# Compressed interaction network over gathered embeddings with an MLP tower

A Trainium2 kernel in raw Bass, and a series of changes to it. Each change is traced through the code, then its result is given.

The kernel works through 16 periods of 64 batch rows. Pool gathers embedding rows into `emb`, PE turns them into `spread`, Scalar copies them into `field`, and SP lists the fields in DRAM and reads them back as `rows` and `mates`. Vector and Pool form the products of each interaction layer in `prod` and `prod0`, PE contracts them into `acc0` and `acc`, and Scalar applies the ReLU. Pool halves the layer outputs in `zin12` and `zin3`, Vector adds the last pairs into `za` and `zc`, Scalar copies `zc` into `zb`, and PE and Scalar run the MLP tower on groups of periods. Counting semaphores order every hand-over between engines and every reuse of a buffer whose contents another engine reads.

## The inputs

The reference program's inputs, by name, type and shape:

~~~text
dense_ctx: float32 [1024, 16]
ids: int32 [1024, 32]
tbl_0: float32 [1250, 16]
tbl_1: float32 [125000, 16]
tbl_2: float32 [1000, 16]
tbl_3: float32 [125000, 16]
tbl_4: float32 [1000, 16]
tbl_5: float32 [12500, 16]
tbl_6: float32 [1250, 16]
tbl_7: float32 [1000, 16]
tbl_8: float32 [1000, 16]
tbl_9: float32 [125000, 16]
tbl_10: float32 [1000, 16]
tbl_11: float32 [1000, 16]
tbl_12: float32 [1250, 16]
tbl_13: float32 [125000, 16]
tbl_14: float32 [1000, 16]
tbl_15: float32 [12500, 16]
tbl_16: float32 [125000, 16]
tbl_17: float32 [1000, 16]
tbl_18: float32 [1250, 16]
tbl_19: float32 [125000, 16]
tbl_20: float32 [12500, 16]
tbl_21: float32 [1000, 16]
tbl_22: float32 [1250, 16]
tbl_23: float32 [12500, 16]
tbl_24: float32 [12500, 16]
tbl_25: float32 [125000, 16]
tbl_26: float32 [1000, 16]
tbl_27: float32 [1000, 16]
tbl_28: float32 [1000, 16]
tbl_29: float32 [1250, 16]
tbl_30: float32 [12500, 16]
tbl_31: float32 [12500, 16]
W_top1: float32 [208, 512]
b_top1: float32 [512]
W_top2: float32 [512, 256]
b_top2: float32 [256]
W_top3: float32 [256, 1]
L0_rec_W0: float32 [32, 32, 64]
L0_rec_W1: float32 [32, 64, 64]
L0_rec_W2: float32 [32, 64, 64]
~~~

## The kernel

This version passes the check below.

~~~python
import concourse.bass as bass
from concourse import mybir
from contextlib import ExitStack
COPIES = "CCCCDABDABDABDABCDABCDABCDABCD"
LIST_PARTS = ((0, 16, 0, 5, 3, 4), (0, 16, 1, 16, 4, 4), (0, 16, 0, 18, 4, 3), (0, 8, 1, 0, 1, 4), (8, 8, 1, 4, 3, 4))
LAYER0_TILES = (0, 1, 2, 3, 4)
MATES = 104
def field_of(copy):
    return 8 * "ABCD".index(COPIES[copy // 8]) + copy % 8
def cin_tower_kernel(nc, dense_t, ids, table, first_row, w_top1, b_top1, w_top2, b_top2, w_top3,
                     w0_in, w0_swapped_in, w1_in, w2_in, y_out):
    fp32, i32 = mybir.dt.float32, mybir.dt.int32
    ALU, ACT = mybir.AluOpType, mybir.ActivationFunctionType
    P = 128
    _, PERIODS, GATHERS = ids.shape
    FIELDS = len(first_row)
    EMB = table.shape[1]
    HID = w1_in.shape[2]
    CTX, BATCH = dense_t.shape
    TOP1, TOP2 = w_top1.shape[1], w_top2.shape[1]
    BT = BATCH // PERIODS
    HALF = 512
    PART = HALF // 2
    N = 2 * HALF
    DH = EMB // 2
    QUAD = P // FIELDS
    PAIR = 2
    EMBS = 2
    TILES = FIELDS // QUAD
    STEPS = 2 * TILES
    UNITS = 2
    QUADS = TILES // UNITS
    SUBS = 2 * PERIODS
    L0 = len(LAYER0_TILES)
    RING0 = 5
    GROUPS = [(0, 4), (4, 4)]
    FIRST = [(0, 2), (2, 2), (4, 1), (5, 3)]
    BUFFERS = 3
    LISTS = 3
    RING = 5
    YV, FIELD = 96, 96
    LENGTH = 8 * len(COPIES)
    LAST = PERIODS - 1
    def streams(j):
        if j == 0:
            return [(1, 0), (1, 1)]
        if j == SUBS - 1:
            return [(2, j - 1), (2, j)]
        return [(1, j + 1), (2, j - 1)]
    def slot_of(layer, s):
        return max(s - 1, 0) if layer == 1 else min(s + 1, SUBS - 1)
    def vector_units(j):
        a, b = streams(j)
        if 1 <= j < SUBS - 1:
            a, b = b, a
        if j == 1:
            return [(*stream, half, u) for half in range(2) for stream in (a, b) for u in range(UNITS)]
        if j == SUBS - 1:
            return [(*stream, half, u) for stream in (a, b) for half in range(2) for u in range(UNITS)]
        return [(*stream, half, u) for half in range(2) for u in range(UNITS) for stream in (a, b)]
    MADE = [unit for j in range(SUBS) for unit in vector_units(j)]
    def made(layer, s, half, u):
        return MADE.index((layer, s, half, u)) + 1
    def pairs_of(j, half, u):
        return 2 * UNITS * j + UNITS * half + u + 1
    def taken(layer, s, half, u):
        j = slot_of(layer, s)
        return pairs_of(j, half, u) if j < SUBS - 1 else made(layer, s, half, u) - pairs_of(j, 0, 0) + 1
    FIELDS_AT = {(0, 3): 2}
    SUM0 = {}
    for q in range(3, PERIODS):
        FIELDS_AT[2 * q - 5, 3] = q
    for q in range(2, PERIODS):
        SUM0[2 * q - 2, 0] = [(k, q) for k in range(3)]
        SUM0[2 * q - 2, 1] = [(k, q) for k in range(3, L0)]
    STRETCH = GATHERS // 4
    def stretches(q):
        if q < 2:
            return [(0, GATHERS, 0)]
        if q == 2:
            return [(0, 9, 0), (9, 4, pairs_of(0, 0, 0)), (13, 3, pairs_of(0, 0, 1))]
        if q == 3:
            return [(0, 5, pairs_of(0, 1, 0)), (5, 5, pairs_of(0, 1, 1))]
        return [(0, 5, 0), (5, 5, pairs_of(2, 1, 0)), (10, 6, pairs_of(3, 0, 0))]
    Y_FIRST = 13
    TOWER = [(0, 4), (4, 4), (8, 4), (12, 2), (14, 2)]
    TOWER_AT = {(11, 1): (0, 0), (13, 1): (0, 1), (15, 1): (0, 2), (17, 1): (0, 3),
                (19, 1): (1, 0), (21, 1): (1, 1), (23, 1): (1, 2), (25, 1): (1, 3),
                (27, 1): (2, 0), (29, 0): (2, 1), (29, 2): (2, 2), (30, 0): (2, 3),
                (30, 1): (3, 0), (31, 0): (3, 1)}
    def top1_stages(g):
        return 2 if TOWER[g][1] == 4 else 1
    def stages(g):
        return top1_stages(g) + 2
    def stages_before(g):
        return sum(stages(a) for a in range(g))
    def on_vector(q):
        return q < 2
    def made_before(q, k, vector):
        return sum(on_vector(a) == vector for a in range(q + 1) for b in range(L0) if (a, b) < (q, k))
    def slot(q, t):
        return q % BUFFERS * TILES + t
    def wait_for(eng, sem, value):
        if value > 0:
            eng.wait_ge(sem, value)
    with ExitStack() as ctx:
        def sb(name, shape, dt=fp32):
            return ctx.enter_context(nc.sbuf_tensor(name, shape, dt))
        def ps(name, shape):
            return ctx.enter_context(nc.psum_tensor(name, shape, fp32))
        def sem(name):
            return ctx.enter_context(nc.semaphore(name))
        w0 = sb("w0", [P, L0, HID])
        w1 = sb("w1", [P, STEPS, HID])
        w2 = sb("w2", [P, STEPS, HID])
        t1a = sb("t1a", [P, TOP1])
        t1b_yv = sb("t1b_yv", [P, TOP1])
        t1b, yv = t1b_yv[0:HID + CTX, :], t1b_yv[YV:YV + 1, :]
        t2 = sb("t2", [P, TOP1 // P, TOP2])
        t3 = sb("t3", [P, TOP2 // P])
        b1 = sb("b1", [P, TOP1 // P])
        b2 = sb("b2", [P, TOP2 // P])
        ident = sb("ident", [P, P])
        idx = sb("idx", [P, PERIODS, GATHERS], i32)
        emb = [sb(f"emb{n}", [P, GATHERS * EMB]) for n in range(EMBS)]
        rows = sb("rows", [P, BUFFERS * TILES, N])
        mates = sb("mates", [P, N])
        prod0 = sb("prod0", [P, RING0, N])
        prod = sb("prod", [P, RING, QUADS, HALF])
        base = prod0[:, 0, 0:GATHERS].bitcast(i32)
        zin12 = [sb(f"zin12{n}", [P, N]) for n in range(2)]
        zin3 = sb("zin3", [P, N])
        za = sb("za", [P, BATCH])
        zb_field = sb("zb_field", [P, N])
        zb, field = zb_field[0:HID + CTX, :], zb_field[FIELD:FIELD + FIELDS, :]
        zc = [sb(f"zc{n}", [P, BT]) for n in range(2)]
        h1 = sb("h1", [P, TOP1 // P, 4 * BT])
        h2 = sb("h2", [P, TOP2 // P, 4 * BT])
        w3_row, b2_row = mates[:, 0:TOP2], mates[0:1, TOP2:2 * TOP2]
        ones, y_last = mates[0:1, HALF:HALF + P], mates[:, HALF + P:HALF + P + 1]
        w0_swapped = h1[:, :, :].rearrange("p m b -> p (m b)")[:, 0:L0 * HID].rearrange("p (t k) -> p t k", k=HID)
        x1 = [ps(f"x1{n}", [P, HALF]) for n in "ab"]
        x2 = [ps(f"x2{n}", [P, HALF]) for n in "ab"]
        acc = [ps(f"acc{n}", [P, HALF]) for n in "ab"]
        acc0 = ps("acc0", [P, HALF])
        spread = ps("spread", [P, HALF])
        tower = spread
        top2_last, y_row = acc[1], x1[1][0:1, 0:P]
        field_dram = nc.dram_tensor("field_dram", [LISTS, LENGTH, N], fp32, kind="Internal").ap()
        s_w0, s_w0sum, s_w12 = sem("s_w0"), sem("s_w0sum"), sem("s_w12")
        s_top, s_ctx = sem("s_top"), sem("s_ctx")
        s_idx, s_base, s_at = sem("s_idx"), sem("s_base"), sem("s_at")
        s_ident0, s_ident = sem("s_ident0"), sem("s_ident")
        s_gather = [sem(f"s_gather{n}") for n in range(EMBS)]
        s_turned, s_field, s_listed = sem("s_turned"), sem("s_field"), sem("s_listed")
        s_mates = sem("s_mates")
        s_rows = [sem(f"s_rows{g}") for g in range(len(GROUPS))]
        s_first = [sem(f"s_first{t}") for t in range(len(FIRST))]
        s_prod0v, s_prod0p = sem("s_prod0v"), sem("s_prod0p")
        s_prod, s_used = sem("s_prod"), sem("s_used")
        s_l0 = sem("s_l0")
        s_x1 = [sem(f"s_x1{n}") for n in "ab"]
        s_x2 = [sem(f"s_x2{n}") for n in "ab"]
        s_z1, s_z2, s_z3 = sem("s_z1"), sem("s_z2"), sem("s_z3")
        s_eight, s_four, s_half12, s_half3 = sem("s_eight"), sem("s_four"), sem("s_half12"), sem("s_half3")
        s_za, s_zb, s_zc = sem("s_za"), sem("s_zb"), sem("s_zc")
        s_tower, s_act, s_y = sem("s_tower"), sem("s_act"), sem("s_y")
        s_wide, s_ones, s_z3v = sem("s_wide"), sem("s_ones"), sem("s_z3v")
        s_last1, s_last_h1, s_last2 = sem("s_last1"), sem("s_last_h1"), sem("s_last2")
        s_last3, s_last_row, s_last_y = sem("s_last3"), sem("s_last_row"), sem("s_last_y")
        def tower_cols(g):
            first, count = TOWER[g]
            return slice(first * BT, (first + count) * BT)
        def y_of(g):
            at = tower_cols(g).start % TOP1
            return yv[:, at:at + TOWER[g][1] * BT]
        def third(p):
            upper = p % 2 if p < LAST - 1 else LAST - p
            return slice(upper * HID, (upper + 1) * HID)
        def sums_alone(s):
            return acc0 if s % 2 else acc[1]
        def last_group(g):
            return g == len(TOWER) - 1
        def top1_sums(g, j):
            width = TOWER[g][1] * BT
            return (x1[0], acc[0], *x2)[j][:, 0:width] if last_group(g) else tower[:, j * width:(j + 1) * width]
        def x_of(layer, s):
            return x2 if (layer, s) == (1, 1) else x1 if layer == 1 or s == SUBS - 1 else x2
        block = ctx.enter_context(nc.Block())
        @block.sync
        def _(sp):
            def list_fields(q):
                sp.wait_ge(s_field, q + 1)
                if q >= LISTS:
                    sp.wait_ge(s_prod, made(1, 2 * (q - LISTS), 0, UNITS - 1))
                for j, count, half, first, step, times in LIST_PARTS:
                    to = bass.AP(field_dram.tensor, (q % LISTS * LENGTH + first * 8) * N,
                                 [[HALF, 2 * count], [step * 8 * N, times], [1, HALF]])
                    part = bass.AP(zb_field[:, :].tensor, (FIELD + 2 * j) * N + half * HALF,
                                   [[N, 2 * count], [0, times], [1, HALF]])
                    sp.dma_start(to, part).then_inc(s_listed, 16)
                sp.wait_ge(s_listed, (q + 1) * len(LIST_PARTS) * 16)
            def mates_in(q):
                wait_for(sp, s_prod0v, made_before(q, 0, True))
                wait_for(sp, s_prod0p, made_before(q, 0, False))
                part = bass.AP(field_dram.tensor, (q % LISTS * LENGTH + MATES) * N, [[N, P], [1, N]])
                sp.dma_start(mates[:, :], part).then_inc(s_mates, 16)
            def spread_rows(q, t, count, done):
                part = bass.AP(field_dram.tensor, (q % LISTS * LENGTH + t) * N, [[N, P], [1, count * N]])
                to = slot(q, t)
                sp.dma_start(rows[:, to:to + count, :], part).then_inc(done, 16)
            def rows_in(q, g):
                t, count = GROUPS[g]
                if q >= BUFFERS:
                    sp.wait_ge(s_prod, made(2, 2 * (q - BUFFERS) + 1, 1, g))
                wait_for(sp, s_rows[g], (q - 1) * 16)
                spread_rows(q, t, count, s_rows[g])
            def y_send(g):
                if last_group(g):
                    sp.wait_ge(s_last_y, 1)
                else:
                    sp.wait_ge(s_act, stages_before(g + 1))
                sp.dma_start(y_out[tower_cols(g), :].rearrange("b o -> o b"), y_of(g)).then_inc(s_y, 16)
            sp.dma_start(idx[:, :, :], ids).then_inc(s_idx, 16)
            sp.dma_start(w0[:, :, :], w0_in).then_inc(s_w0, 16)
            sp.dma_start(w0_swapped, w0_swapped_in).then_inc(s_w0, 16)
            for w, w_in in ((w1, w1_in), (w2, w2_in)):
                sp.dma_start(w[:, :, :], w_in).then_inc(s_w12, 16)
            sp.dma_start(t1a[:, :], w_top1[0:P, :]).then_inc(s_top, 16)
            sp.dma_start(t1b[:, :], w_top1[P:, :]).then_inc(s_top, 16)
            sp.dma_start(t2[:, :, :], w_top2.rearrange("(t p) n -> p t n", p=P)).then_inc(s_top, 16)
            sp.dma_start(t3[:, :], w_top3.rearrange("(t p) o -> p (t o)", p=P),
                         allow_slow_non_contiguous=True).then_inc(s_top, 16)
            sp.dma_start(b1[:, :], b_top1.rearrange("(t p) -> p t", p=P),
                         allow_slow_non_contiguous=True).then_inc(s_top, 16)
            sp.dma_start(b2[:, :], b_top2.rearrange("(t p) -> p t", p=P),
                         allow_slow_non_contiguous=True).then_inc(s_top, 16)
            sp.dma_start(zb[HID:HID + CTX, :], dense_t).then_inc(s_ctx, 16)
            list_fields(0)
            mates_in(0)
            for g, (t, count) in enumerate(FIRST):
                spread_rows(0, t, count, s_first[g])
            for q in range(1, PERIODS):
                list_fields(q)
                mates_in(q)
                for g in range(len(GROUPS)):
                    rows_in(q, g)
                if q == Y_FIRST:
                    y_send(0)
                    sp.wait_ge(s_y, 16)
            sp.wait_ge(s_prod0p, (PERIODS - 2) * L0)
            sp.dma_start(w3_row, bass.AP(w_top3.tensor, w_top3.offset, [[0, P], [1, TOP2]])).then_inc(s_wide, 16)
            sp.dma_start(b2_row, b_top2.rearrange("(o n) -> o n", o=1)).then_inc(s_wide, 16)
            y_send(1)
            sp.wait_ge(s_y, 32)
            for g in range(2, len(TOWER)):
                y_send(g)
            sp.wait_ge(s_y, len(TOWER) * 16)
        @block.gpsimd
        def _(pool):
            nc.gpsimd.memset(ident[:, :], 0.0).then_inc(s_ident0, 1)
            pool.wait_ge(s_ident0, 1)
            nc.gpsimd.affine_select(out=ident[:, :], in_=ident[:, :], compare_op=ALU.not_equal, fill=1.0,
                                    base=0, pattern=[[-1, P]], channel_multiplier=1).then_inc(s_ident, 1)
            def gather(q, first, count):
                if q >= PERIODS:
                    return
                if first == 0:
                    wait_for(pool, s_turned, q - EMBS + 1)
                for j in range(first, first + count):
                    pool.indirect_dma_start(
                        out=emb[q % EMBS][:, j * EMB:(j + 1) * EMB], out_offset=None, in_=table,
                        in_offset=bass.IndirectOffsetOnAxis(ap=idx[:, q, j:j + 1], axis=0)
                    ).then_inc(s_gather[q % EMBS], 16)
            def gather_early(q):
                for first, count, pairs in stretches(q):
                    wait_for(pool, s_used, pairs)
                    gather(q, first, count)
            def product0(q, k):
                t = LAYER0_TILES[k]
                if k == 0:
                    pool.wait_ge(s_mates, (q + 1) * 16)
                for g, (start, _) in enumerate(GROUPS):
                    if t == start:
                        pool.wait_ge(s_rows[g], q * 16)
                wait_for(pool, s_l0, q * L0 + k - RING0 + 1)
                nc.gpsimd.tensor_tensor(prod0[:, (q * L0 + k) % RING0, :], rows[:, slot(q, t), :], mates[:, :],
                                        ALU.mult).then_inc(s_prod0p, 1)
            def add_halves(z, n, done):
                by_d = z.rearrange("k (b d) -> k b d", d=EMB)
                nc.gpsimd.tensor_tensor(by_d[:, :, 0:DH], by_d[:, :, 0:DH], by_d[:, :, DH:EMB], ALU.add).then_inc(s_eight, 1)
                pool.wait_ge(s_eight, n)
                nc.gpsimd.tensor_tensor(by_d[:, :, 0:QUAD], by_d[:, :, 0:QUAD], by_d[:, :, QUAD:DH], ALU.add).then_inc(s_four, 1)
                pool.wait_ge(s_four, n)
                nc.gpsimd.tensor_tensor(by_d[:, :, 0:PAIR], by_d[:, :, 0:PAIR], by_d[:, :, PAIR:QUAD], ALU.add).then_inc(done, 1)
            def halve12(p):
                pool.wait_ge(s_z1, p + 1)
                pool.wait_ge(s_z2, 2 * p + 2)
                add_halves(zin12[p % 2][:, :], p + p // 2 + 1, s_half12)
            def halve3(p):
                pool.wait_ge(s_z3, 2 * p + 2)
                if p == LAST - 1:
                    pool.wait_ge(s_half12, PERIODS)
                    add_halves(zin3[third(p), :], PERIODS + p // 2 + 1, s_half3)
                else:
                    add_halves(zin3[:, :], p + p // 2 + 2, s_half3)
            pool.wait_ge(s_at, 1)
            gather_early(0)
            pool.wait_ge(s_turned, 1)
            gather_early(1)
            pool.wait_ge(s_l0, L0)
            gather_early(2)
            gather_early(3)
            halve12(0)
            gather(3, 10, 2)
            gather(3, 3 * STRETCH, STRETCH)
            for k in range(L0):
                product0(2, k)
            gather_early(4)
            for q in range(3, PERIODS):
                for k in range(3):
                    product0(q, k)
                gather(q + 2, 0, STRETCH)
                for k in range(3, L0):
                    product0(q, k)
                gather(q + 2, STRETCH, STRETCH)
                halve12(q - 2)
                gather(q + 2, 2 * STRETCH, STRETCH)
                if q % 2 == 1:
                    halve3(q - 2)
                gather(q + 2, 3 * STRETCH, STRETCH)
            halve12(LAST - 1)
            pool.wait_ge(s_prod0p, (PERIODS - 2) * L0)
            nc.gpsimd.memset(ones, 1.0).then_inc(s_ones, 1)
            halve12(LAST)
            halve3(LAST - 1)
        @block.vector
        def _(dve):
            for f, row in enumerate(first_row):
                part = slice(f // GATHERS * BT, (f // GATHERS + 1) * BT)
                last = nc.vector.memset(base[part, f % GATHERS:f % GATHERS + 1], row)
            last.then_inc(s_base, 1)
            dve.wait_ge(s_base, 1)
            dve.wait_ge(s_idx, 16)
            base_row = base.rearrange("q (o j) -> q o j", o=1).to_broadcast([P, PERIODS, GATHERS])
            nc.vector.tensor_tensor(idx[:, :, :], idx[:, :, :], base_row, ALU.add).then_inc(s_at, 1)
            dve.wait_ge(s_w0, 32)
            nc.vector.tensor_tensor(w0[:, :, :], w0[:, :, :], w0_swapped, ALU.add).then_inc(s_w0sum, 1)
            def rows_wait(q, t):
                if q == 0:
                    for g, (start, _) in enumerate(FIRST):
                        if t == start:
                            dve.wait_ge(s_first[g], 16)
                else:
                    for g, (start, _) in enumerate(GROUPS):
                        if t == start:
                            dve.wait_ge(s_rows[g], q * 16)
            def product0(q, k):
                t = LAYER0_TILES[k]
                if k == 0:
                    dve.wait_ge(s_mates, (q + 1) * 16)
                rows_wait(q, t)
                wait_for(dve, s_l0, q * L0 + k - RING0 + 1)
                nc.vector.tensor_tensor(prod0[:, (q * L0 + k) % RING0, :], rows[:, slot(q, t), :], mates[:, :],
                                        ALU.mult).then_inc(s_prod0v, 1)
            def outer(layer, s, half, u):
                n = made(layer, s, half, u) - 1
                q, c = s // 2, s % 2
                if (layer, half, c) == (1, 0, 0):
                    for t in range(QUADS * u, QUADS * (u + 1)):
                        rows_wait(q, t)
                if u == 0:
                    dve.wait_ge((s_x1 if layer == 1 else s_x2)[half], s + 1)
                if n >= RING:
                    dve.wait_ge(s_used, taken(*MADE[n - RING]))
                at = slot(q, QUADS * u)
                parts = 2 if n == len(MADE) - 1 else 1
                count = QUADS // parts
                xs = x_of(layer, s)[half][:, :].rearrange("q (o n) -> q o n", o=1).to_broadcast([P, count, HALF])
                for t in range(0, QUADS, count):
                    nc.vector.tensor_tensor(prod[:, n % RING, t:t + count, :],
                                            rows[:, at + t:at + t + count, c * HALF:(c + 1) * HALF], xs,
                                            ALU.mult).then_inc(s_prod, 1)
            def sum_d(to, z, count, done):
                nc.vector.tensor_reduce(to[:, :], z[:, :].rearrange("k (b d) -> k b d", d=EMB)[:, :, 0:count],
                                        mybir.AxisListType.X, ALU.add).then_inc(done, 1)
            def sum12(p):
                dve.wait_ge(s_half12, p + 1)
                sum_d(za[:, p * BT:(p + 1) * BT], zin12[p % 2], PAIR, s_za)
            def sum3(p):
                if p < LAST:
                    dve.wait_ge(s_half3, (p + 1) // 2 if p < LAST - 1 else PERIODS // 2)
                if p < LAST - 1:
                    wait_for(dve, s_zb, p - 3)
                    sum_d(zc[p // 2 % 2], zin3, PAIR, s_zc)
                elif p == LAST - 1:
                    wait_for(dve, s_zb, p - 2)
                    sum_d(zc[p // 2 % 2][third(p), :], zin3[third(p), :], PAIR, s_zc)
                else:
                    s, by_d = 2 * p + 1, zin3[third(p), :].rearrange("k (b d) -> k d b", d=EMB)
                    dve.wait_ge(s_used, taken(2, s, 1, UNITS - 1))
                    nc.vector.tensor_scalar_max(by_d[:, DH:DH + DH // 2, :],
                                                sums_alone(s)[0:HID, 0:PART].rearrange("k (d b) -> k d b", b=BT),
                                                0.0).then_inc(s_z3v, 1)
                    dve.wait_ge(s_z3, 2 * p + 2)
                    dve.wait_ge(s_z3v, 1)
                    sum_d(zb[0:HID, p * BT:(p + 1) * BT], zin3[third(p), :], EMB, s_zb)
            for k in range(L0):
                product0(0, k)
            for j in range(SUBS):
                for i, unit in enumerate(vector_units(j)):
                    outer(*unit)
                    if j % 2 == 1:
                        if i == 2 and j > 1:
                            sum12(j // 2 - 1)
                        if i == 5 and j == SUBS - 1:
                            sum12(LAST)
                        if i == 6 and j > 1 and (j % 4 == 1 or j == SUBS - 1):
                            sum3(j // 2 - 1)
                if j == 0:
                    for k in range(L0):
                        product0(1, k)
            sum3(LAST)
            dve.wait_ge(s_wide, 32)
            dve.wait_ge(s_last2, 1)
            nc.vector.scalar_tensor_tensor(w3_row, top2_last[:, 0:TOP2], 0.0, w3_row, ALU.max, ALU.mult,
                                           accum_out=y_last).then_inc(s_last3, 1)
        @block.tensor
        def _(pe):
            def turn_fields(q, towers):
                wait_for(pe, s_field, q)
                wait_for(pe, s_act, towers)
                pe.wait_ge(s_gather[q % EMBS], (q // EMBS + 1) * GATHERS * 16)
                by_d = emb[q % EMBS][:, :].rearrange("b (n d) -> b d n", d=DH)
                for d in range(DH):
                    part = slice(d % QUAD * FIELDS, (d % QUAD + 1) * FIELDS)
                    mm = nc.tensor.matmul(spread[part, d // QUAD * P:(d // QUAD + 1) * P], by_d[:, d, :], ident[:, :],
                                          start=True, stop=True)
                mm.then_inc(s_turned, 1)
            def contract(to, w, operand, first, last):
                for c in range(2):
                    mm = nc.tensor.matmul(to[c * HID:(c + 1) * HID, :], w, operand[:, c * HALF:(c + 1) * HALF],
                                          start=first, stop=last)
                return mm
            def keep_busy(to, times):
                for _ in range(times):
                    nc.tensor.matmul(to, w1[:, 0:2, :].rearrange("p s k -> p (s k)"),
                                     w2[:, 0:TILES, :].rearrange("p s k -> p (s k)"), start=True, stop=True)
            def layer0(k, q):
                if on_vector(q):
                    pe.wait_ge(s_prod0v, made_before(q, k, True) + 1)
                else:
                    pe.wait_ge(s_prod0p, made_before(q, k, False) + 1)
                if k == 0:
                    wait_for(pe, s_x1[1], 2 * q)
                    wait_for(pe, s_z1, q)
                contract(acc0, w0[:, k, :], prod0[:, (q * L0 + k) % RING0, :], k == 0, k == L0 - 1).then_inc(s_l0, 1)
            def outer(j, half, u):
                units = [(*stream, half, u) for stream in streams(j)]
                pe.wait_ge(s_prod, max(made(*unit) for unit in units))
                if (half, u) == (0, 0) and j >= 2:
                    pe.wait_ge(s_x2[1], j)
                for i in range(QUADS):
                    step = half * TILES + QUADS * u + i
                    for side, (layer, s, _, _) in enumerate(units):
                        mm = nc.tensor.matmul(acc[j % 2][side * HID:(side + 1) * HID, :],
                                              (w1 if layer == 1 else w2)[:, step, :],
                                              prod[:, (made(layer, s, half, u) - 1) % RING, i, :],
                                              start=(step == 0), stop=(step == STEPS - 1))
                mm.then_inc(s_used, 1)
            def outer_alone(s, half, u):
                n = made(2, s, half, u) - 1
                pe.wait_ge(s_prod, n + 1)
                if (half, u) == (0, 0):
                    if s % 2 == 0:
                        pe.wait_ge(s_x2[1], SUBS - 1)
                    else:
                        pe.wait_ge(s_z1, PERIODS)
                for i in range(QUADS):
                    step = half * TILES + QUADS * u + i
                    if n == len(MADE) - 1 and i == QUADS // 2:
                        pe.wait_ge(s_prod, n + 2)
                    for c in range(2):
                        mm = nc.tensor.matmul(sums_alone(s)[c * HID:(c + 1) * HID, 0:PART],
                                              w2[:, step, :], prod[:, n % RING, i, c * PART:(c + 1) * PART],
                                              start=(step == 0), stop=(step == STEPS - 1))
                mm.then_inc(s_used, 1)
            def tower_step(g, stage, fields):
                first, count = TOWER[g]
                width = count * BT
                cols = tower_cols(g)
                parts = TOP1 // P // top1_stages(g)
                wait_for(pe, s_act, stages_before(g) + stage)
                pe.wait_ge(s_field, fields)
                if stage < top1_stages(g):
                    m = [slice((parts * stage + j) * P, (parts * stage + j + 1) * P) for j in range(parts)]
                    pe.wait_ge(s_za, first + count)
                    pe.wait_ge(s_zb, first + count)
                    for j in range(parts):
                        nc.tensor.matmul(top1_sums(g, j), t1a[:, m[j]], za[:, cols], start=True, stop=False)
                        mm = nc.tensor.matmul(top1_sums(g, j), t1b[:, m[j]], zb[:, cols], start=False, stop=True)
                elif stage == top1_stages(g):
                    for j in range(TOP2 // P):
                        for k in range(TOP1 // P):
                            mm = nc.tensor.matmul(tower[:, j * width:(j + 1) * width], t2[:, k, j * P:(j + 1) * P],
                                                  h1[:, k, 0:width], start=(k == 0), stop=(k == TOP1 // P - 1))
                else:
                    for k in range(TOP2 // P):
                        mm = nc.tensor.matmul(tower[0:1, 0:width], t3[:, k:k + 1], h2[:, k, 0:width],
                                              start=(k == 0), stop=(k == TOP2 // P - 1))
                mm.then_inc(s_tower, 1)
            def last_tower(g, fields):
                first, count = TOWER[g]
                cols = tower_cols(g)
                m = [slice(j * P, (j + 1) * P) for j in range(TOP1 // P)]
                pe.wait_ge(s_za, first + count)
                pe.wait_ge(s_z2, SUBS)
                pe.wait_ge(s_z3, SUBS - 2)
                for j in range(TOP1 // P):
                    nc.tensor.matmul(top1_sums(g, j), t1a[:, m[j]], za[:, cols], start=True, stop=False)
                pe.wait_ge(s_z3, SUBS - 1)
                pe.wait_ge(s_wide, 32)
                pe.wait_ge(s_ones, 1)
                nc.tensor.matmul(top2_last[:, 0:TOP2], ones, b2_row, start=True, stop=False)
                pe.wait_ge(s_zb, first + count)
                for j in range(TOP1 // P):
                    nc.tensor.matmul(top1_sums(g, j), t1b[:, m[j]], zb[:, cols], start=False,
                                     stop=True).then_inc(s_last1, 1)
                for k in range(TOP1 // P):
                    pe.wait_ge(s_last_h1, k + 1)
                    mm = nc.tensor.matmul(top2_last[:, 0:TOP2], h1[:, k, 0:count * BT], t2[:, k, :], start=False,
                                          stop=(k == TOP1 // P - 1))
                mm.then_inc(s_last2, 1)
                tower_step(g - 1, 2, fields)
                pe.wait_ge(s_last3, 1)
                nc.tensor.matmul(y_row, y_last, ident[:, :], start=True, stop=True).then_inc(s_last_row, 1)
            pe.wait_ge(s_ident, 1)
            turn_fields(0, 0)
            pe.wait_ge(s_w12, 32)
            pe.wait_ge(s_listed, len(LIST_PARTS) * 16)
            keep_busy(acc[1][:, :], 5)
            pe.wait_ge(s_w0sum, 1)
            for k in range(L0):
                layer0(k, 0)
            turn_fields(1, 0)
            keep_busy(acc[1][:, :], 5)
            pe.wait_ge(s_top, 6 * 16)
            pe.wait_ge(s_ctx, 16)
            towers, turned = 0, 2
            for j in range(SUBS):
                for i in range(2 * UNITS if j < SUBS - 1 else 4 * UNITS):
                    if j < SUBS - 1:
                        outer(j, i // UNITS, i % UNITS)
                    else:
                        outer_alone(*vector_units(j)[i][1:])
                    if (j, i) == (0, 2 * UNITS - 1):
                        for k in range(L0):
                            layer0(k, 1)
                    if (j, i) in TOWER_AT:
                        g, stage = TOWER_AT[j, i]
                        tower_step(g, stage, turned)
                        towers += 1
                    if (j, i) in FIELDS_AT:
                        turn_fields(FIELDS_AT[j, i], towers)
                        turned += 1
                    if (j, i) == (0, 2 * UNITS - 1):
                        keep_busy(acc[1][:, :], 5)
                    if (j, i) == (1, UNITS - 1):
                        pe.wait_ge(s_field, turned)
                        keep_busy(spread[:, :], 3)
                    for k, q in SUM0.get((j, i), []):
                        layer0(k, q)
            last_tower(len(TOWER) - 1, turned)
        @block.scalar
        def _(act):
            def fields_out(q):
                act.wait_ge(s_turned, q + 1)
                wait_for(act, s_listed, q * len(LIST_PARTS) * 16)
                by_d = field[:, :].rearrange("n (f g d b) -> n d g f b", f=2, g=DH // QUAD, b=BT)
                turned = spread[:, 0:2 * P].rearrange("q (g f b) -> q g f b", f=2, b=BT)
                for d in range(QUAD):
                    last = nc.scalar.activation(by_d[:, d, :, :, :], turned[d * FIELDS:(d + 1) * FIELDS, :, :, :], ACT.Copy)
                last.then_inc(s_field, 1)
            def relu_twice(to, src, done):
                for h in range(2):
                    last = nc.scalar.activation(to[h * HID:(h + 1) * HID, :], src, ACT.Relu)
                last.then_inc(done, 1)
            def relu_changed_over(to, src, done):
                for block in range(P // FIELDS):
                    of = (block + 1) % 2 * FIELDS
                    last = nc.scalar.activation(to[block * FIELDS:(block + 1) * FIELDS, :], src[of:of + FIELDS, :],
                                                ACT.Relu)
                last.then_inc(done, 1)
            def relu_by_d(to, src, c, count):
                by_d = to.rearrange("k (b d) -> k d b", d=EMB)
                return nc.scalar.activation(by_d[:, c * count:(c + 1) * count, :], src.rearrange("k (d b) -> k d b", b=BT),
                                            ACT.Relu)
            def layer0_of(s):
                return acc0[s % 2 * HID:(s % 2 + 1) * HID, :]
            def stream_of(layer, s):
                j = slot_of(layer, s)
                side = streams(j).index((layer, s))
                return acc[j % 2][side * HID:(side + 1) * HID, :]
            def input1(s, half):
                if s >= 2:
                    act.wait_ge(s_prod, made(1, 0 if s == 2 else s - 1, half, UNITS - 1))
                if half == 0:
                    act.wait_ge(s_l0, (s // 2 + 1) * L0)
                    relu_twice(x_of(1, s)[0], layer0_of(s), s_x1[0])
                else:
                    relu_changed_over(x_of(1, s)[1], layer0_of(s), s_x1[1])
            def input2(s, half):
                act.wait_ge(s_used, taken(1, s, 1, UNITS - 1))
                last = (1, 1) if s == 0 else (1, s) if s == SUBS - 1 else (2, s - 1)
                act.wait_ge(s_prod, made(*last, half, UNITS - 1))
                if half == 0:
                    relu_twice(x_of(2, s)[0], stream_of(1, s), s_x2[0])
                else:
                    relu_changed_over(x_of(2, s)[1], stream_of(1, s), s_x2[1])
            def z1(q):
                if q >= 2:
                    act.wait_ge(s_za, q - 1)
                for c in range(2):
                    last = relu_by_d(zin12[q % 2][0:HID, :], layer0_of(2 * q + c), c, DH)
                last.then_inc(s_z1, 1)
            def z2(s):
                act.wait_ge(s_used, taken(1, s, 1, UNITS - 1))
                relu_by_d(zin12[s // 2 % 2][HID:P, :], stream_of(1, s), s % 2, DH).then_inc(s_z2, 1)
            def z3(s):
                act.wait_ge(s_used, taken(2, s, 1, UNITS - 1))
                wait_for(act, s_zc, s // 4)
                if slot_of(2, s) < SUBS - 1:
                    last = relu_by_d(zin3[third(s // 2), :], stream_of(2, s), s % 2, DH)
                else:
                    for c in range(2) if s < SUBS - 1 else (1,):
                        last = relu_by_d(zin3[third(s // 2), :], sums_alone(s)[c * HID:(c + 1) * HID, 0:PART], s % 2 * 2 + c, DH // 2)
                last.then_inc(s_z3, 1)
            def zb_out(periods):
                act.wait_ge(s_zc, periods[-1] // 2 + 1)
                for p in periods:
                    nc.scalar.activation(zb[0:HID, p * BT:(p + 1) * BT], zc[p // 2 % 2][third(p), :],
                                         ACT.Copy).then_inc(s_zb, 1)
            def tower_step(g, stage):
                width = TOWER[g][1] * BT
                parts = TOP1 // P // top1_stages(g)
                act.wait_ge(s_tower, stages_before(g) + stage + 1)
                if stage == stages(g) - 1 and g >= 2:
                    act.wait_ge(s_y, 16 if g == 2 else 32)
                if stage < top1_stages(g):
                    for j in range(parts):
                        m = parts * stage + j
                        done = nc.scalar.activation(h1[:, m, 0:width], top1_sums(g, j), ACT.Relu,
                                                    bias=b1[:, m:m + 1])
                elif stage == top1_stages(g):
                    for j in range(TOP2 // P):
                        done = nc.scalar.activation(h2[:, j, 0:width], tower[:, j * width:(j + 1) * width], ACT.Relu,
                                                    bias=b2[:, j:j + 1])
                else:
                    done = nc.scalar.activation(y_of(g), tower[0:1, 0:width], ACT.Copy)
                done.then_inc(s_act, 1)
            fields_out(0)
            input1(0, 0)
            input1(1, 0)
            fields_out(1)
            input1(0, 1)
            input1(1, 1)
            z1(0)
            act.wait_ge(s_top, 6 * 16)
            input2(0, 0)
            input2(0, 1)
            input1(2, 0)
            fields_out(2)
            input1(2, 1)
            z1(1)
            z2(0)
            z2(1)
            for j in range(1, SUBS):
                if j >= 2:
                    input2(j - 1, 1)
                    if j < SUBS - 1:
                        input1(j + 1, 1)
                    if j == SUBS - 1:
                        input2(j, 0)
                        input2(j, 1)
                    z2(j)
                    z3(j - 2)
                    if j % 4 == 2 and j > 2:
                        zb_out([j // 2 - 3, j // 2 - 2])
                    if (j - 1, 3) in FIELDS_AT:
                        fields_out(FIELDS_AT[j - 1, 3])
                    if j % 2 == 1 and j < SUBS - 1:
                        z1(j // 2 + 1)
                if j < SUBS - 1:
                    input2(j, 0)
                if j < SUBS - 2:
                    input1(j + 2, 0)
                for i in range(4 * UNITS):
                    if (j, i) in TOWER_AT:
                        tower_step(*TOWER_AT[j, i])
            z3(SUBS - 2)
            zb_out([LAST - 1])
            z3(SUBS - 1)
            for j in range(TOP1 // P):
                act.wait_ge(s_last1, j + 1)
                nc.scalar.activation(h1[:, j, 0:TOWER[-1][1] * BT], top1_sums(len(TOWER) - 1, j), ACT.Relu,
                                     bias=b1[:, j:j + 1]).then_inc(s_last_h1, 1)
            tower_step(len(TOWER) - 2, 2)
            act.wait_ge(s_last_row, 1)
            nc.scalar.activation(y_of(len(TOWER) - 1), y_row, ACT.Copy).then_inc(s_last_y, 1)
def kernel(**inputs):
    import numpy as np
    import concourse.bacc as bacc
    from concourse.bass_utils import run_bass_kernel_spmd
    nc = bacc.Bacc("TRN2", target_bir_lowering=False, num_devices=1)
    given = dict(inputs)
    given["dense_t"] = np.asarray(given.pop("dense_ctx")).T
    fields = np.asarray(given["ids"]).shape[1]
    tables = [np.asarray(given.pop(f"tbl_{f}")) for f in range(fields)]
    given["table"] = np.concatenate(tables)
    first_row = [sum(len(t) for t in tables[:f]) for f in range(fields)]
    given["ids"] = np.asarray(given["ids"]).reshape(16, 64, 2, 16).transpose(2, 1, 0, 3).reshape(128, 16, 16)
    p, s = np.arange(128)[:, None], np.arange(16)[None, :]
    m = np.array([[field_of(a + t) for t in range(8)] for a in range(128)])
    h = p % 32 + 32 * ((p // 32 + s // 8) % 2)
    for name in ("L0_rec_W1", "L0_rec_W2"):
        given[name] = np.asarray(given[name])[np.tile(m, 2), h]
    w0 = np.asarray(given.pop("L0_rec_W0"))
    given["w0"], given["w0_swapped"] = np.zeros((2, 128, len(LAYER0_TILES), w0.shape[2]), w0.dtype)
    seen = set()
    for k, tile in enumerate(LAYER0_TILES):
        for q in range(128):
            a, b = field_of(q + MATES), m[q, tile]
            if (a, b) not in seen:
                given["w0"][q, k] = w0[a, b]
                if a != b:
                    given["w0_swapped"][q, k] = w0[b, a]
                seen |= {(a, b), (b, a)}
    assert len(seen) == w0.shape[0] * w0.shape[1]
    arrays, aps = {}, {}
    for name, value in given.items():
        a = np.ascontiguousarray(value)
        arrays[f"in_{name}"] = a
        aps[name] = nc.dram_tensor(f"in_{name}", a.shape, mybir.dt.from_np(a.dtype), kind="ExternalInput").ap()
    batch = inputs["ids"].shape[0]
    y = nc.dram_tensor("out_y", (batch, 1), mybir.dt.float32, kind="ExternalOutput").ap()
    cin_tower_kernel(nc, aps["dense_t"], aps["ids"], aps["table"], first_row,
                     aps["W_top1"], aps["b_top1"], aps["W_top2"], aps["b_top2"], aps["W_top3"],
                     aps["w0"], aps["w0_swapped"], aps["L0_rec_W1"], aps["L0_rec_W2"], y)
    return run_bass_kernel_spmd(nc, [arrays], core_ids=[0]).results[0]["out_y"]
~~~

## The check

Each version is built for the chip and then run in the instruction-level simulator with its race detector on. The run must end, and the outputs must be finite and agree with the reference within bounds. A version can fail by a data race (a PSUM bank conflict among them), a semaphore race, a deadlock, NaN or inf, wrong values, a read of memory that it has not written, or a refusal by the build. The simulator fills memory that was never written with NaN and refuses most reads of bytes that still belong to an earlier tile.

## Change 1, to the kernel above

~~~diff
--- before.py
+++ after.py
@@ -153,10 +153,11 @@
         s_ident0, s_ident = sem("s_ident0"), sem("s_ident")
         s_gather = [sem(f"s_gather{n}") for n in range(EMBS)]
         s_turned, s_field, s_listed = sem("s_turned"), sem("s_field"), sem("s_listed")
+        s_field_v, s_l0c, s_near = sem("s_field_v"), sem("s_l0c"), sem("s_near")
         s_mates = sem("s_mates")
         s_rows = [sem(f"s_rows{g}") for g in range(len(GROUPS))]
         s_first = [sem(f"s_first{t}") for t in range(len(FIRST))]
-        s_prod0v, s_prod0p = sem("s_prod0v"), sem("s_prod0p")
+        s_prod0v, s_prod0p, s_prod0c = sem("s_prod0v"), sem("s_prod0p"), sem("s_prod0c")
         s_prod, s_used = sem("s_prod"), sem("s_used")
         s_l0 = sem("s_l0")
         s_x1 = [sem(f"s_x1{n}") for n in "ab"]
@@ -430,7 +431,7 @@
             def turn_fields(q, towers):
                 wait_for(pe, s_field, q)
                 wait_for(pe, s_act, towers)
-                pe.wait_ge(s_gather[q % EMBS], (q // EMBS + 1) * GATHERS * 16)
+                pe.wait_ge(s_gather[q % EMBS], ((q // EMBS + 1) * GATHERS - (q % EMBS == 0)) * 16)
                 by_d = emb[q % EMBS][:, :].rearrange("b (n d) -> b d n", d=DH)
                 for d in range(DH):
                     part = slice(d % QUAD * FIELDS, (d % QUAD + 1) * FIELDS)
~~~

The change allocates four semaphores that no instruction uses, and lowers by 16 the value of `s_gather[0]` for which `turn_fields` waits when `q` is even. Two things are to be checked: whether all `GATHERS` indirect DMAs into `emb[0]` have landed before the matmuls of `turn_fields` read it, and whether the four added semaphores fit beside the existing ones.

In `gather_early(0)` Pool issues 16 indirect DMAs into `emb[0]` without a wait between them, one for each 16-column piece. Each ends in `.then_inc(s_gather[q % EMBS], 16)`, so the full count for period 0 is 16 × 16 = 256. `turn_fields(0, 0)` now waits for (1 × 16 − 1) × 16 = 240, and its waits on `s_field` and `s_act` have the value 0, so `wait_for` emits neither. Each matmul reads `by_d[:, d, :]`, which takes columns from all 16 pieces.

The Trainium skill's page "DMA: Bandwidth & Descriptors" states that a DMA's 16 is made of single increments from engines that finish independently, and that increments of later DMAs can fill the count for an earlier one. The value 240 is therefore met by the first fifteen gathers, and equally by the last fifteen, with a piece still missing. For `q` = 2 the value 496 leaves the same gap.

The kernel makes 53 semaphores and the diff names four more, `s_field_v`, `s_l0c`, `s_near` and `s_prod0c`. A core has 256, of which some are reserved, and 57 fit. The lowered wait on `s_gather[0]` is a semaphore race.

Verdict: it fails with a semaphore race.

Result: the version failed with a semaphore race.

~~~text
SemaphoreRace: PE (I-2277) waits for semaphore $110 s_gather0 >= 240, which can be met by Pool (I-347) (incremented it to 16), Pool (I-350) (incremented it to 32), Pool (I-353) (incremented it to 48), Pool (I-356) (incremented it to 64), Pool (I-359) (incremented it to 80), Pool (I-362) (incremented it to 96), Pool (I-365) (incremented it to 112), Pool (I-368) (incremented it to 128), Pool (I-371) (incremented it to 144), Pool (I-374) (incremented it to 160), Pool (I-377) (incremented it to 176), Pool (I-380) (incremented it to 192), Pool (I-383) (incremented it to 208), Pool (I-386) (incremented it to 224), Pool (I-389) (incremented it to 240) and also by Pool (I-350) (incremented it to 32), Pool (I-353) (incremented it to 48), Pool (I-356) (incremented it to 64), Pool (I-359) (incremented it to 80), Pool (I-362) (incremented it to 96), Pool (I-365) (incremented it to 112), Pool (I-368) (incremented it to 128), Pool (I-371) (incremented it to 144), Pool (I-374) (incremented it to 160), Pool (I-377) (incremented it to 176), Pool (I-380) (incremented it to 192), Pool (I-383) (incremented it to 208), Pool (I-386) (incremented it to 224), Pool (I-389) (incremented it to 240), Pool (I-392) (incremented it to 256): on hardware the wait may pass after either.
~~~

## Change 2, to the kernel above

~~~diff
--- before.py
+++ after.py
@@ -408,15 +408,8 @@
             for k in range(L0):
                 product0(0, k)
             for j in range(SUBS):
-                for i, unit in enumerate(vector_units(j)):
+                for unit in vector_units(j):
                     outer(*unit)
-                    if j % 2 == 1:
-                        if i == 2 and j > 1:
-                            sum12(j // 2 - 1)
-                        if i == 5 and j == SUBS - 1:
-                            sum12(LAST)
-                        if i == 6 and j > 1 and (j % 4 == 1 or j == SUBS - 1):
-                            sum3(j // 2 - 1)
                 if j == 0:
                     for k in range(L0):
                         product0(1, k)
~~~

The change removes from the Vector engine's loop every call of `sum12` and every call of `sum3` except `sum3(LAST)`. Two things are to be checked: whether `s_za` reaches the values for which `z1`, `tower_step` and `last_tower` wait, with `za` written, and whether `s_zc` reaches the values for which `z3` and `zb_out` wait, with `zc` written.

`s_za` is incremented only by `sum_d` inside `sum12`, and the removed lines held every call of `sum12`. `za` is then never written and `s_za` stays 0. `z1(q)` waits for `s_za` >= q − 1 when q >= 2, so the first such wait is in `z1(2)`, which Scalar reaches at j = 3 with the value 1. Scalar stops there.

The other engines follow. `input2(3, 0)` stands after `z1(2)` on Scalar, so `s_x2[0]` stays at 3. Vector finishes 4 × 8 = 32 units and stops before `outer(2, 3, 0, 0)`, which needs 4. PE at j = 4 needs `s_prod` >= 34 and has 32. Pool in `halve3(1)` needs `s_z3` >= 4 and has 2. SP in `list_fields(4)` needs `s_field` >= 5 and has 4. None of them adds to `s_za`.

`s_zc` has the same fault: only `sum3` for p < `LAST` increments it, and those calls are gone. Its first waits are `z3(4)` and `zb_out([0, 1])` at j = 6, behind the stop at j = 3. The kernel deadlocks.

Verdict: it deadlocks.

Result: the version deadlocked.

~~~text
DeadlockException: Deadlock detected!
simulate(): machine quiescent with 10 timeline(s) still parked — deadlock:
  Core 0: ACT is stuck at I-4158 (Activation, kernel.py:589): s_za (Sem138) is 0 and must be >= 1. Nothing found on this core adds to it.
  Core 0: DVE is stuck at I-1625 (EventSemaphore, just before kernel.py:381): s_x2a (Sem129) is 3 and must be >= 4. ACT I-4163 (Activation, kernel.py:579) would add 1, but comes 4 instructions after I-4158, where ACT is stuck; 28 more instructions would add to it.
  Core 0: PL is stuck at I-674 (TensorTensor, kernel.py:291): s_z3 (Sem133) is 2 and must be >= 4. ACT I-4182 (Activation, kernel.py:589) would add 1, but comes 18 instructions after I-4158, where ACT is stuck; 29 more instructions would add to it.
[cut]
~~~

## Change 3, to the kernel above

~~~diff
--- before.py
+++ after.py
@@ -34,7 +34,9 @@
     L0 = len(LAYER0_TILES)
     RING0 = 5
     GROUPS = [(0, 4), (4, 4)]
-    FIRST = [(0, 2), (2, 2), (4, 1), (5, 3)]
+    FIRST = [(0, 1), (1, 1), (2, 2), (4, 1), (5, 3)]
+    SIDES = ((0, 2), (1, 3, 4))
+    NEAR = 10
     BUFFERS = 3
     LISTS = 3
     RING = 5
@@ -153,10 +155,11 @@
         s_ident0, s_ident = sem("s_ident0"), sem("s_ident")
         s_gather = [sem(f"s_gather{n}") for n in range(EMBS)]
         s_turned, s_field, s_listed = sem("s_turned"), sem("s_field"), sem("s_listed")
+        s_field_v, s_l0c, s_near = sem("s_field_v"), sem("s_l0c"), sem("s_near")
         s_mates = sem("s_mates")
         s_rows = [sem(f"s_rows{g}") for g in range(len(GROUPS))]
         s_first = [sem(f"s_first{t}") for t in range(len(FIRST))]
-        s_prod0v, s_prod0p = sem("s_prod0v"), sem("s_prod0p")
+        s_prod0v, s_prod0p, s_prod0c = sem("s_prod0v"), sem("s_prod0p"), sem("s_prod0c")
         s_prod, s_used = sem("s_prod"), sem("s_used")
         s_l0 = sem("s_l0")
         s_x1 = [sem(f"s_x1{n}") for n in "ab"]
@@ -187,18 +190,30 @@
         def x_of(layer, s):
             return x2 if (layer, s) == (1, 1) else x1 if layer == 1 or s == SUBS - 1 else x2
         block = ctx.enter_context(nc.Block())
+        def list_side(eng, q, side):
+            for j, count, half, first, step, times in [LIST_PARTS[i] for i in SIDES[side]]:
+                to = bass.AP(field_dram.tensor, (q % LISTS * LENGTH + first * 8) * N,
+                             [[HALF, 2 * count], [step * 8 * N, times], [1, HALF]])
+                part = bass.AP(zb_field[:, :].tensor, (FIELD + 2 * j) * N + half * HALF,
+                               [[N, 2 * count], [0, times], [1, HALF]])
+                eng.dma_start(to, part).then_inc(s_listed, 16)
+        def fields_ready(eng, q):
+            eng.wait_ge(s_field, q + 1)
+            if q == 0:
+                eng.wait_ge(s_field_v, 1)
+        def turned_parts():
+            by_d = field[:, :].rearrange("n (f g d b) -> n d g f b", f=2, g=DH // QUAD, b=BT)
+            turned = spread[:, 0:2 * P].rearrange("q (g f b) -> q g f b", f=2, b=BT)
+            return [(by_d[:, d, :, :, :], turned[d * FIELDS:(d + 1) * FIELDS, :, :, :]) for d in range(QUAD)]
         @block.sync
         def _(sp):
             def list_fields(q):
-                sp.wait_ge(s_field, q + 1)
+                fields_ready(sp, q)
                 if q >= LISTS:
                     sp.wait_ge(s_prod, made(1, 2 * (q - LISTS), 0, UNITS - 1))
-                for j, count, half, first, step, times in LIST_PARTS:
-                    to = bass.AP(field_dram.tensor, (q % LISTS * LENGTH + first * 8) * N,
-                                 [[HALF, 2 * count], [step * 8 * N, times], [1, HALF]])
-                    part = bass.AP(zb_field[:, :].tensor, (FIELD + 2 * j) * N + half * HALF,
-                                   [[N, 2 * count], [0, times], [1, HALF]])
-                    sp.dma_start(to, part).then_inc(s_listed, 16)
+                list_side(sp, q, 0)
+                if q >= LISTS:
+                    list_side(sp, q, 1)
                 sp.wait_ge(s_listed, (q + 1) * len(LIST_PARTS) * 16)
             def mates_in(q):
                 wait_for(sp, s_prod0v, made_before(q, 0, True))
@@ -306,7 +321,6 @@
                     add_halves(zin3[:, :], p + p // 2 + 2, s_half3)
             pool.wait_ge(s_at, 1)
             gather_early(0)
-            pool.wait_ge(s_turned, 1)
             gather_early(1)
             pool.wait_ge(s_l0, L0)
             gather_early(2)
@@ -346,6 +360,11 @@
             nc.vector.tensor_tensor(idx[:, :, :], idx[:, :, :], base_row, ALU.add).then_inc(s_at, 1)
             dve.wait_ge(s_w0, 32)
             nc.vector.tensor_tensor(w0[:, :, :], w0[:, :, :], w0_swapped, ALU.add).then_inc(s_w0sum, 1)
+            def fields_half():
+                dve.wait_ge(s_turned, 1)
+                for to, src in turned_parts()[QUAD // 2:]:
+                    last = nc.vector.tensor_copy(to, src)
+                last.then_inc(s_field_v, 1)
             def rows_wait(q, t):
                 if q == 0:
                     for g, (start, _) in enumerate(FIRST):
@@ -361,8 +380,14 @@
                     dve.wait_ge(s_mates, (q + 1) * 16)
                 rows_wait(q, t)
                 wait_for(dve, s_l0, q * L0 + k - RING0 + 1)
-                nc.vector.tensor_tensor(prod0[:, (q * L0 + k) % RING0, :], rows[:, slot(q, t), :], mates[:, :],
-                                        ALU.mult).then_inc(s_prod0v, 1)
+                if (q, k) == (0, L0 - 1):
+                    for c, done in ((0, s_prod0c), (1, s_prod0v)):
+                        part = slice(c * HALF, (c + 1) * HALF)
+                        nc.vector.tensor_tensor(prod0[:, k, part], rows[:, slot(q, t), part], mates[:, part],
+                                                ALU.mult).then_inc(done, 1)
+                else:
+                    nc.vector.tensor_tensor(prod0[:, (q * L0 + k) % RING0, :], rows[:, slot(q, t), :], mates[:, :],
+                                            ALU.mult).then_inc(s_prod0v, 1)
             def outer(layer, s, half, u):
                 n = made(layer, s, half, u) - 1
                 q, c = s // 2, s % 2
@@ -405,6 +430,7 @@
                     dve.wait_ge(s_z3, 2 * p + 2)
                     dve.wait_ge(s_z3v, 1)
                     sum_d(zb[0:HID, p * BT:(p + 1) * BT], zin3[third(p), :], EMB, s_zb)
+            fields_half()
             for k in range(L0):
                 product0(0, k)
             for j in range(SUBS):
~~~

The change splits the field listing into two sides, adds a Vector copy `fields_half`, halves one layer-0 product, splits `FIRST` further and drops a Pool wait on `s_turned`. Two things are to be checked: whether all five parts are issued for `q < LISTS`, so that `s_listed` reaches its waited value, and whether `fields_half` and `fields_out(0)` write `field` without an unordered overlap.

`SIDES` gives side 0 the parts 0 and 2, and side 1 the parts 1, 3 and 4. `list_fields` issues side 1 only under `if q >= LISTS`, and `LISTS` is 3. For q = 0 `s_listed` gets 2 × 16 = 32 while SP waits for 80, which nothing supplies. That wait stands behind `fields_ready`, which needs `s_field` and `s_field_v`. Both are incremented by the copies out of `spread`, so the copies are met first.

`fields_half` waits for `s_turned` >= 1 and copies d = 2 and 3, partitions 64-127 of `spread`. `fields_out(0)` waits for the same `s_turned` >= 1 and still runs `for d in range(QUAD)` over all four, so it reads those partitions too and writes the same bytes of `field`. No wait orders the copies of the two engines.

`spread` is [128, 512] in fp32, one 2 KiB bank. The Trainium skill's page "PSUM — Partial Sum Buffer" states that a ScalarE read and a VectorE read of one bank in one 32-partition quadrant collide. At d = 2, partitions 64-95, the two reads of `spread` are unordered: a data race.

Verdict: it fails with a data race.

Result: the version failed with a data race.

~~~text
PsumBankConflict: PSUM bank conflict (core 0): Activation READ(spread) and the earlier DVE READ(spread) both use PSUM bank 7, partitions 64-95, and nothing orders them: the earlier instruction is DVE instruction #35 and engine Activation is only synchronized with DVE instructions through #33. Two engines may not access one 2048-byte PSUM bank within the same 32-partition quadrant at the same time, reads included and whether or not their bytes overlap (here partitions 64-95 on DVE and 64-95 on Activation): the bank is one single-ported RAM per partition and the hardware does not arbitrate. On trn2 the NEFF runs to completion and NRT reports TRAINIUM_NC_ERROR_TYPE_PSUM_COLLISION (NRT_EXEC_COMPLETED_WITH_ERR, code 1004), a colliding read can return corrupted data and a colliding Activation or DVE write is mostly dropped; measured for every pairing of a PE write, an Activation read or write and a DVE read or write in one block, clean across quadrants and across banks. Order the two with a semaphore wait, or put them on different banks. (neuron-cc's scheduler fences such pairs, in a pass concourse does not run; Tile serializes the accesses to each PSUM bank.)
[cut]
~~~

## Change 4, to the kernel above

~~~diff
--- before.py
+++ after.py
@@ -162,7 +162,7 @@
         s_x1 = [sem(f"s_x1{n}") for n in "ab"]
         s_x2 = [sem(f"s_x2{n}") for n in "ab"]
         s_z1, s_z2, s_z3 = sem("s_z1"), sem("s_z2"), sem("s_z3")
-        s_eight, s_four, s_half12, s_half3 = sem("s_eight"), sem("s_four"), sem("s_half12"), sem("s_half3")
+        s_eight, s_four, s_pair = sem("s_eight"), sem("s_four"), sem("s_pair")
         s_za, s_zb, s_zc = sem("s_za"), sem("s_zb"), sem("s_zc")
         s_tower, s_act, s_y = sem("s_tower"), sem("s_act"), sem("s_y")
         s_wide, s_ones, s_z3v = sem("s_wide"), sem("s_ones"), sem("s_z3v")
@@ -286,24 +286,28 @@
                 wait_for(pool, s_l0, q * L0 + k - RING0 + 1)
                 nc.gpsimd.tensor_tensor(prod0[:, (q * L0 + k) % RING0, :], rows[:, slot(q, t), :], mates[:, :],
                                         ALU.mult).then_inc(s_prod0p, 1)
-            def add_halves(z, n, done):
+            def add_halves(to, z, n, done):
                 by_d = z.rearrange("k (b d) -> k b d", d=EMB)
                 nc.gpsimd.tensor_tensor(by_d[:, :, 0:DH], by_d[:, :, 0:DH], by_d[:, :, DH:EMB], ALU.add).then_inc(s_eight, 1)
                 pool.wait_ge(s_eight, n)
                 nc.gpsimd.tensor_tensor(by_d[:, :, 0:QUAD], by_d[:, :, 0:QUAD], by_d[:, :, QUAD:DH], ALU.add).then_inc(s_four, 1)
                 pool.wait_ge(s_four, n)
-                nc.gpsimd.tensor_tensor(by_d[:, :, 0:PAIR], by_d[:, :, 0:PAIR], by_d[:, :, PAIR:QUAD], ALU.add).then_inc(done, 1)
+                nc.gpsimd.tensor_tensor(by_d[:, :, 0:PAIR], by_d[:, :, 0:PAIR], by_d[:, :, PAIR:QUAD], ALU.add).then_inc(s_pair, 1)
+                pool.wait_ge(s_pair, n)
+                nc.gpsimd.tensor_tensor(to, by_d[:, :, 0], by_d[:, :, 1], ALU.add).then_inc(done, 1)
             def halve12(p):
                 pool.wait_ge(s_z1, p + 1)
                 pool.wait_ge(s_z2, 2 * p + 2)
-                add_halves(zin12[p % 2][:, :], p + p // 2 + 1, s_half12)
+                add_halves(za[:, p * BT:(p + 1) * BT], zin12[p % 2][:, :], p + p // 2 + 1, s_za)
             def halve3(p):
                 pool.wait_ge(s_z3, 2 * p + 2)
                 if p == LAST - 1:
-                    pool.wait_ge(s_half12, PERIODS)
-                    add_halves(zin3[third(p), :], PERIODS + p // 2 + 1, s_half3)
-                else:
-                    add_halves(zin3[:, :], p + p // 2 + 2, s_half3)
+                    pool.wait_ge(s_za, PERIODS)
+                    wait_for(pool, s_zb, p - 2)
+                    add_halves(zc[p // 2 % 2][third(p), :], zin3[third(p), :], PERIODS + p // 2 + 1, s_zc)
+                else:
+                    wait_for(pool, s_zb, p - 3)
+                    add_halves(zc[p // 2 % 2][:, :], zin3[:, :], p + p // 2 + 2, s_zc)
             pool.wait_ge(s_at, 1)
             gather_early(0)
             pool.wait_ge(s_turned, 1)
@@ -381,46 +385,26 @@
                     nc.vector.tensor_tensor(prod[:, n % RING, t:t + count, :],
                                             rows[:, at + t:at + t + count, c * HALF:(c + 1) * HALF], xs,
                                             ALU.mult).then_inc(s_prod, 1)
-            def sum_d(to, z, count, done):
-                nc.vector.tensor_reduce(to[:, :], z[:, :].rearrange("k (b d) -> k b d", d=EMB)[:, :, 0:count],
-                                        mybir.AxisListType.X, ALU.add).then_inc(done, 1)
-            def sum12(p):
-                dve.wait_ge(s_half12, p + 1)
-                sum_d(za[:, p * BT:(p + 1) * BT], zin12[p % 2], PAIR, s_za)
-            def sum3(p):
-                if p < LAST:
-                    dve.wait_ge(s_half3, (p + 1) // 2 if p < LAST - 1 else PERIODS // 2)
-                if p < LAST - 1:
-                    wait_for(dve, s_zb, p - 3)
-                    sum_d(zc[p // 2 % 2], zin3, PAIR, s_zc)
-                elif p == LAST - 1:
-                    wait_for(dve, s_zb, p - 2)
-                    sum_d(zc[p // 2 % 2][third(p), :], zin3[third(p), :], PAIR, s_zc)
-                else:
-                    s, by_d = 2 * p + 1, zin3[third(p), :].rearrange("k (b d) -> k d b", d=EMB)
-                    dve.wait_ge(s_used, taken(2, s, 1, UNITS - 1))
-                    nc.vector.tensor_scalar_max(by_d[:, DH:DH + DH // 2, :],
-                                                sums_alone(s)[0:HID, 0:PART].rearrange("k (d b) -> k d b", b=BT),
-                                                0.0).then_inc(s_z3v, 1)
-                    dve.wait_ge(s_z3, 2 * p + 2)
-                    dve.wait_ge(s_z3v, 1)
-                    sum_d(zb[0:HID, p * BT:(p + 1) * BT], zin3[third(p), :], EMB, s_zb)
+            def last_sum3(p):
+                s, by_d = 2 * p + 1, zin3[third(p), :].rearrange("k (b d) -> k d b", d=EMB)
+                dve.wait_ge(s_used, taken(2, s, 1, UNITS - 1))
+                nc.vector.tensor_scalar_max(by_d[:, DH:DH + DH // 2, :],
+                                            sums_alone(s)[0:HID, 0:PART].rearrange("k (d b) -> k d b", b=BT),
+                                            0.0).then_inc(s_z3v, 1)
+                dve.wait_ge(s_z3, 2 * p + 2)
+                dve.wait_ge(s_z3v, 1)
+                nc.vector.tensor_reduce(zb[0:HID, p * BT:(p + 1) * BT],
+                                        zin3[third(p), :].rearrange("k (b d) -> k b d", d=EMB),
+                                        mybir.AxisListType.X, ALU.add).then_inc(s_zb, 1)
             for k in range(L0):
                 product0(0, k)
             for j in range(SUBS):
-                for i, unit in enumerate(vector_units(j)):
+                for unit in vector_units(j):
                     outer(*unit)
-                    if j % 2 == 1:
-                        if i == 2 and j > 1:
-                            sum12(j // 2 - 1)
-                        if i == 5 and j == SUBS - 1:
-                            sum12(LAST)
-                        if i == 6 and j > 1 and (j % 4 == 1 or j == SUBS - 1):
-                            sum3(j // 2 - 1)
                 if j == 0:
                     for k in range(L0):
                         product0(1, k)
-            sum3(LAST)
+            last_sum3(LAST)
             dve.wait_ge(s_wide, 32)
             dve.wait_ge(s_last2, 1)
             nc.vector.scalar_tensor_tensor(w3_row, top2_last[:, 0:TOP2], 0.0, w3_row, ALU.max, ALU.mult,
~~~

The change moves the last pair sum into `za` and `zc` from the Vector engine to a fourth Pool add ordered by `s_pair`. Two things are to be checked: whether the `s_za` and `s_zc` increments from Pool cover every reader of `za` and `zc` and every reuse of `zin12` and `zin3`, and whether the `s_zb` waits in `halve3` close no cycle with Pool's other work.

The last three adds of `add_halves` wait for `s_eight`, `s_four` and `s_pair` to reach `n`, which runs from 1 to 24 over the calls. The fourth add reads `zin12` or `zin3` last, writes `za` or `zc` and increments `done`. `z1(q)` refills `zin12` after `s_za` >= q − 1, the end of `halve12(q - 2)`, and `z2` follows `z1`. `z3(s)` refills `zin3` after `s_zc` >= s // 4. PE reads `za` after `first + count`; `zb_out` reads `zc` after at most 8 of 8 increments. `last_sum3` follows matmuls behind `tower_step(3, 0)`, whose `s_zb` >= 14 implies `halve3(13)`. `halve3(LAST - 1)` starts at partition 64, and `pool.wait_ge(s_za, PERIODS)` holds it until `halve12(LAST)` has finished.

Before `halve3(p)` rewrites `zc`, `s_zb` >= p − 3 covers its former reader, period p − 4; for p = 14 the value 12 covers period 11. Scalar issues that `zb_out` at j = 2p − 4, or 26, and the `z3` that brings `s_z3` to 2p + 2 at j = 2p + 3, or 31. Pool already waits for the later one on a strict FIFO queue, so the `s_zb` waits close no cycle.

Verdict: it passes the check.

Result: the version passed the check.

## Change 5, on top of change 4

~~~diff
--- before.py
+++ after.py
@@ -292,9 +292,7 @@
                 pool.wait_ge(s_eight, n)
                 nc.gpsimd.tensor_tensor(by_d[:, :, 0:QUAD], by_d[:, :, 0:QUAD], by_d[:, :, QUAD:DH], ALU.add).then_inc(s_four, 1)
                 pool.wait_ge(s_four, n)
-                nc.gpsimd.tensor_tensor(by_d[:, :, 0:PAIR], by_d[:, :, 0:PAIR], by_d[:, :, PAIR:QUAD], ALU.add).then_inc(s_pair, 1)
-                pool.wait_ge(s_pair, n)
-                nc.gpsimd.tensor_tensor(to, by_d[:, :, 0], by_d[:, :, 1], ALU.add).then_inc(done, 1)
+                nc.gpsimd.tensor_tensor(by_d[:, :, 0:PAIR], by_d[:, :, 0:PAIR], by_d[:, :, PAIR:QUAD], ALU.add).then_inc(done, 1)
             def halve12(p):
                 pool.wait_ge(s_z1, p + 1)
                 pool.wait_ge(s_z2, 2 * p + 2)
~~~

The change removes the fourth Pool add of `add_halves` with its `s_pair` increment and wait, so that the `PAIR` add increments `done`. Two things are to be checked: whether `za` and `zc` hold the finished sums when `s_za` and `s_zc` are incremented, and whether the two values per sum left in `zin12` and `zin3` are added together before those buffers are refilled.

In the version it starts from, the fourth add is the only instruction that writes `to`, which is a slice of `za` in `halve12` and `zc[p // 2 % 2]` in `halve3`. With it gone, the parameter `to` is used by no line of `add_halves`. The `PAIR` add writes `by_d[:, :, 0:PAIR]` in place and increments `done`, so `s_za` still counts to 16 and `s_zc` to 8, while `za` and `zc` are never written.

The two values per sum stay in columns 0 and 1 of each group of 16 in `zin12` and `zin3`, and no line adds them. `z1(2)` passes `s_za` >= 1 and overwrites them in the lower half of `zin12[0]`; `z3(4)` passes `s_zc` >= 1 and overwrites them in the lower half of `zin3`. The sums are lost.

Every wait is met, so the readers run. `zb_out([0, 1])` on Scalar at j = 6 waits for `s_zc` >= 1 and copies `zc[0][third(0), :]`. The first reader of `za` is `tower_step(0, 0)` on PE, which waits for `s_zb` >= 4 and so comes later. The copy in `zb_out` reads `zc[0]`, memory that no instruction has written.

Verdict: it reads memory that it has not written, or goes out of bounds.

Result: the version read memory that it had not written, or went out of bounds.

~~~text
RuntimeError: Attempt to read data for sbuf tensor zc0 (id: 28) accessed memory that's uninitialized
~~~
